# A change to a kernel

A Trainium2 kernel in Tile for eight cores. Each change is traced through the code before it is run; then its result is given, and at the end why.

## The inputs

From the reference program:

~~~python
kernel_name = 'mk_decoder_postln_d1_seqx_r4_d3e54d'
~~~

The reference program's inputs, by name, type and shape, before any split over the cores:

~~~text
x: bfloat16 [8, 256, 512]
ctx_2048: bfloat16 [8, 256, 512]
L0_attn_Wi: bfloat16 [512, 512]
L0_attn_Wf: bfloat16 [512, 512]
L0_attn_Wg: bfloat16 [512, 512]
L0_attn_w_norm: bfloat16 [512]
L0_attn_Wo: bfloat16 [512, 512]
L0_xattn_w: bfloat16 [512]
L0_xattn_u: bfloat16 [512]
L0_ffn_w_gate_up: bfloat16 [2816, 512]
L0_ffn_w_down: bfloat16 [512, 1408]
~~~

## The kernel

This version passes the check below.

~~~python
import concourse.bass as bass
import concourse.tile as tile
from concourse import mybir
BF = mybir.dt.bfloat16
FP16 = mybir.dt.float16
FP = mybir.dt.float32
ALU = mybir.AluOpType
ACT = mybir.ActivationFunctionType
AX = mybir.AxisListType
ALL = ("core_a", "core_b", "hbm")
NEG = -1.0e38
MAGIC = 1536.0
QMAX = 127.0
def input_shard_spec():
    return {
        "x": (ALL, None, None),
        "ctx_2048": (ALL, None, None),
        "L0_ffn_w_gate_up": (ALL, None),
        "L0_ffn_w_down": (ALL, None),
    }
def kernel(tc, ins, outs):
    nc = tc.nc
    x, ctx = ins["x"], ins["ctx_2048"]
    wi, wf, wg, wo = (ins["L0_attn_" + n] for n in ("Wi", "Wf", "Wg", "Wo"))
    wn, ww, wu = ins["L0_attn_w_norm"], ins["L0_xattn_w"], ins["L0_xattn_u"]
    w1, w2 = ins["L0_ffn_w_gate_up"], ins["L0_ffn_w_down"]
    out = outs[0]
    V, S, G, T = nc.vector, nc.scalar, nc.gpsimd, nc.tensor
    with (
        tc.sbuf_pool(name="const", bufs=1) as cp,
        tc.psum_pool(name="pmm", bufs=5) as pmm,
        tc.psum_pool(name="ptp", bufs=2) as ptp,
        tc.psum_pool(name="psm", bufs=1) as psm,
        tc.sbuf_pool(name="work", bufs=2) as wp,
    ):
        def rows(w):
            return w.rearrange("(t p) d -> p t d", p=128)
        xt = cp.tile([128, 2, 512], BF, name="xt")
        raw = {n: cp.tile([128, 4, 512], BF, name="raw" + n) for n in "figo"}
        w1r = cp.tile([128, 3, 512], BF, name="w1r")
        w2r = cp.tile([128, 768], BF, name="w2r")
        ct_ = cp.tile([128, 2, 512], BF, name="ct_")
        vec = cp.tile([12, 128], BF, name="vec")
        A, B = nc.sync.dma_start, nc.scalar.dma_start
        def half(nm, w, h):
            return dict(out=raw[nm][:, 2 * h : 2 * h + 2, :], in_=rows(w[h * 256 : (h + 1) * 256, :]))
        A(out=xt[:], in_=rows(x[0]))
        B(**half("f", wf, 0))
        A(**half("f", wf, 1))
        B(out=w1r[:, 0:2, :], in_=rows(w1[0:256, :]))
        A(out=w1r[0:96, 2, :], in_=w1[256:352, :])
        B(**half("i", wi, 0))
        A(**half("i", wi, 1))
        B(**half("g", wg, 0))
        A(**half("g", wg, 1))
        for k, w in enumerate((wn, ww, wu)):
            A(out=vec[4 * k : 4 * k + 4, :], in_=w[:].rearrange("(t p) -> t p", p=128))
        A(out=w2r[0:64, :], in_=w2[:, 0:768])
        A(out=w2r[64:128, 0:640], in_=w2[:, 768:1408])
        A(out=raw["o"][:], in_=rows(wo[:, :]))
        A(out=ct_[:], in_=rows(ctx[0]))
        ops = {}
        ORDER = ("PE", "ACT", "DVE", "POOL")
        class Op:
            pass
        def op(name, eng, ns, deps, fn, take=None, free=(), at=0):
            o = Op()
            o.name, o.eng, o.ns, o.fn, o.take, o.free, o.at = name, eng, ns, fn, take, free, at
            o.deps = [d for d in deps if d]
            ops[name] = o
        LAG = {"PE": 190, "ACT": 190, "DVE": 150, "POOL": 90}
        SLOTS = {"mm": 5, "tp": 2, "sm": 1}
        def plan():
            users, rank = {n: [] for n in ops}, {}
            for o in ops.values():
                for d in o.deps:
                    users[d].append(o.name)
            def path(n):
                if n not in rank:
                    o = ops[n]
                    rank[n] = o.ns + max(
                        (path(u) + (0 if o.eng == ops[u].eng == "PE" else LAG[o.eng]) for u in users[n]),
                        default=0,
                    )
                return rank[n]
            end, order = {}, []
            free_at = {e: 0 for e in ORDER}
            slots = {k: [0] * v for k, v in SLOTS.items()}
            readers, todo = {}, set(ops)
            for o in ops.values():
                for f in o.free:
                    readers.setdefault(f, set()).add(o.name)
            def ready(o):
                t = max(o.at, free_at[o.eng])
                for d in o.deps:
                    if d not in end:
                        return None
                    p = ops[d]
                    t = max(t, end[d] + (0 if p.eng == o.eng == "PE" else LAG[p.eng]))
                if o.take:
                    if not slots[o.take]:
                        return None
                    t = max(t, min(slots[o.take]))
                return t
            while todo:
                best = None
                for n in todo:
                    t = ready(ops[n])
                    if t is None:
                        continue
                    key = (t, -path(n), n)
                    if best is None or key < best:
                        best = key
                t, _, n = best
                o = ops[n]
                for m in todo:
                    p = ops[m]
                    if p.eng == o.eng and path(m) > path(n) + o.ns:
                        u = ready(p)
                        if u is not None and u < t + WAIT[o.eng] * o.ns and u + p.ns < t + o.ns + p.ns:
                            if u - t < WAIT[o.eng] * o.ns:
                                t, n, o = u, m, p
                todo.discard(n)
                if o.take:
                    slots[o.take].remove(min(slots[o.take]))
                end[n] = t + o.ns
                free_at[o.eng] = end[n]
                for f in o.free:
                    readers[f].discard(n)
                    if not readers[f]:
                        slots[ops[f].take].append(end[n] + 100)
                order.append((t, n))
            return sorted(order), end
        WAIT = {"PE": 0.3, "ACT": 0.3, "DVE": 0.3, "POOL": 0}
        t_ = {}
        def W2(name, tag, shape, dt):
            t_[name] = wp.tile(shape, dt, tag=tag, name=tag)
            return t_[name]
        def psum(pool, name, shape, dt):
            p = dict(mm=pmm, tp=ptp, sm=psm)[pool]
            t_[name] = p.tile(shape, dt, tag=pool, name=name.replace(".", "_"))
            return t_[name]
        def flat(a):
            return a.rearrange("p a b -> p (a b)")
        def tpose(dst_psum, src, idt):
            p = src.shape[0]
            T.transpose(dst_psum, src, idt[0:p, 0:p])
        def absmax(dst, src):
            V.tensor_reduce(dst, src, AX.X, ALU.max, apply_absolute_value=True)
        def ident(dt, name):
            i = cp.tile([128, 128], dt, name=name)
            G.memset(i[:], 1.0)
            G.affine_select(
                out=i[:], in_=i[:], compare_op=ALU.is_equal, fill=0.0,
                base=0, pattern=[[-1, 128]], channel_multiplier=1,
            )
            return i
        def const(shape, dt, name, value, eng=None):
            t = cp.tile(shape, dt, name=name)
            (eng or V).memset(t[:], value)
            return t
        warm = const([128, 512], BF, "warm", 0.0)
        idb = ident(BF, "idb")
        idh = ident(FP16, "idh")
        ones = const([128, 1], BF, "ones", 1.0)
        one1 = const([1, 1], BF, "one1", 1.0)
        mhalf = const([128, 1], FP, "mhalf", -0.5)
        c40 = const([128, 1], FP, "c40", 40.0)
        m3 = const([128, 3], FP, "m3", 1.0)
        V.memset(w2r[64:128, 640:768], 0.0)
        s3, r3 = (cp.tile([128, 3], FP, name=n) for n in ("s3", "r3"))
        s4, r4 = (cp.tile([128, 1], FP, name=n) for n in ("s4", "r4"))
        wh = cp.tile([128, 3, 512], FP16, name="wh")
        wh2 = cp.tile([128, 768], FP16, name="wh2")
        m4 = cp.tile([128, 1], BF, name="m4")
        m5a = cp.tile([1, 128], BF, name="m5a")
        m5 = cp.tile([1, 2, 64], BF, name="m5")
        xT = cp.tile([128, 4, 256], BF, name="xT")
        cT = cp.tile([128, 4, 256], BF, name="cT")
        vT = cp.tile([128, 12], FP, name="vT")
        nw = cp.tile([128, 4], FP, name="nw")
        uw = cp.tile([128, 4], FP, name="uw")
        WT = {nm: cp.tile([128, 4, 512], BF, name="wT" + nm) for nm in "fig"}
        WT["o"] = cp.tile([128, 4, 512], FP16, name="wTo")
        wsend = cp.tile([128, 2112], BF, name="wsend")
        wrecv = cp.tile([128, 8, 2112], BF, name="wrecv")
        orecv = [cp.tile([128, 8, 512], BF, name=f"orecv{c}") for c in range(2)]
        W = 130
        def scan_tiles(nm, dt0, dt1, dto):
            d0 = [None] * 2
            d1 = [None] * 2
            o = [None] * 2
            for c in range(2):
                d0[c] = cp.tile([128, 4, W], dt0, name=f"{nm}d0{c}") if dt0 else None
                d1[c] = cp.tile([128, 4, W], dt1, name=f"{nm}d1{c}")
                o[c] = cp.tile([128, 4 * W + 4], dto, name=f"{nm}o{c}")
                if dt0:
                    G.memset(d0[c][:, :, 0:2], 0.0)
                G.memset(d1[c][:, :, 0:2], NEG if nm == "o" else 0.0)
            return d0, d1, o
        hA, hB, hO = scan_tiles("h", FP, FP, FP16)
        _, oB, oO = scan_tiles("o", None, FP, FP)
        pA, pB, pO = scan_tiles("p", FP, BF, BF)
        _, qB, qO = scan_tiles("q", None, BF, BF)
        wcon = cp.tile([128, 4, W], FP, name="wcon")
        G.memset(wcon[:, :, 0:1], NEG)
        G.memset(wcon[:, :, 1:2], 0.0)
        def cur(o):
            return o[:, 1 : 1 + 4 * W].rearrange("p (a b) -> p a b", a=4)[:, :, 2:W]
        def prev(o):
            return o[:, 2 : 2 + 4 * W].rearrange("p (a b) -> p a b", a=4)[:, :, 0:128]
        def last(o):
            return o[:, 1 : 1 + 4 * W].rearrange("p (a b) -> p a b", a=4)[:, :, W - 1 : W]
        def scan(o, a, b, init, op0, op1):
            V.tensor_tensor_scan(o[:, 1 : 1 + 4 * W], flat(a[:]), flat(b[:]), init, op0, op1)
        def data(t):
            return t[:, :, 2:W]
        def turn(name, dep, at, src, dst, eng, cold):
            def tp():
                p = psum("tp", name + "p", [128, 4, 256], BF)
                for c in range(2):
                    for k in range(4):
                        tpose(p[:, k, c * 128 : (c + 1) * 128], src[:, c, k * 128 : (k + 1) * 128], idb)
            op(name + "p", "PE", 856 if cold else 530, dep, tp, take="tp", at=at)
            copy = V.tensor_copy if eng == "DVE" else S.copy
            op(name, eng, 598 if eng == "DVE" else 904, [name + "p"],
               lambda: copy(dst[:], t_[name + "p"][:]), free=(name + "p",))
        op("spin", "PE", 2135, [], lambda: spin(5), at=0)
        turn("xT", ["spin"], 2650, xt, xT, "DVE", True)
        turn("cT", [], 12500, ct_, cT, "ACT", False)
        def spin(n):
            p = psm.tile([128, 512], FP, tag="sm", name="spin")
            for _ in range(n):
                T.matmul(p[:], warm[:, 0:128], warm[:], start=True, stop=True)
        def wtrans(nm, h, at, eng):
            key = f"w{nm}{h}"
            def tp():
                p = psum("tp", key + "p", [128, 4, 256], BF)
                for e in range(2):
                    for k in range(4):
                        tpose(
                            p[:, k, e * 128 : (e + 1) * 128],
                            raw[nm][:, 2 * h + e, k * 128 : (k + 1) * 128], idb,
                        )
            copy = V.tensor_copy if eng == "DVE" else S.copy
            op(key + "p", "PE", 530, [], tp, take="tp", at=at)
            op(key, eng, 598 if eng == "DVE" else 904, [key + "p"],
               lambda: copy(WT[nm][:, :, h * 256 : (h + 1) * 256], t_[key + "p"][:]),
               free=(key + "p",))
        for nm, h, at, eng in (
            ("f", 0, 3400, "ACT"), ("f", 1, 4200, "ACT"), ("i", 0, 6150, "ACT"),
            ("i", 1, 6900, "DVE"), ("g", 0, 7750, "DVE"), ("g", 1, 8550, "ACT"),
        ):
            wtrans(nm, h, at, eng)
        def vecs():
            p = psum("sm", "pv", [128, 12], BF)
            tpose(p[:], vec[:], idb)
        op("pv", "PE", 60, [], vecs, take="sm", at=8800)
        op("vT", "DVE", 77, ["pv"], lambda: V.tensor_copy(vT[:], t_["pv"][:]), free=("pv",))
        op("nw", "DVE", 70, ["vT"], lambda: V.tensor_scalar(nw[:], vT[:, 0:4], -1.0, None, ALU.mult))
        def wcons():
            for k in range(4):
                G.tensor_copy(wcon[:, k, 2:W], vT[:, 4 + k : 5 + k].to_broadcast([128, 128]))
        def uws():
            G.tensor_tensor(uw[:], vT[:, 4:8], vT[:, 8:12], ALU.add)
            G.tensor_scalar(uw[:], uw[:], -1.0, 40.0, ALU.mult, ALU.add)
        op("wcon", "POOL", 920, ["vT"], wcons)
        op("uw", "POOL", 300, ["vT"], uws)
        def wo_tp(h):
            p = psum("tp", f"wo{h}p", [128, 2, 512], BF)
            for kk in range(2):
                for e in range(4):
                    k = 2 * h + kk
                    tpose(
                        p[:, kk, e * 128 : (e + 1) * 128],
                        raw["o"][:, e, k * 128 : (k + 1) * 128], idb,
                    )
        def wo_ev(h, kk, eng):
            k = 2 * h + kk
            src, dst = t_[f"wo{h}p"][:, kk, :], WT["o"][:, k, :]
            if eng == "DVE":
                V.tensor_scalar(dst, src, nw[:, k : k + 1], None, ALU.mult)
            else:
                S.activation(dst, src, ACT.Copy, scale=nw[:, k : k + 1])
        for h in range(2):
            op(f"wo{h}p", "PE", 530, ["nw"], lambda h=h: wo_tp(h), take="tp", at=10750)
            for kk, eng in enumerate(("DVE", "ACT")):
                op(f"wo{h}{kk}", eng, 392 if eng == "DVE" else 571, [f"wo{h}p", "nw"],
                   lambda h=h, kk=kk, eng=eng: wo_ev(h, kk, eng), free=(f"wo{h}p",))
        row3 = (128, 128, 96)
        def w1_int(t):
            r = row3[t]
            S.activation(
                wh[0:r, t, :], w1r[0:r, t, :], ACT.Copy, bias=MAGIC, scale=r3[0:r, t : t + 1]
            )
        def clip(a):
            V.tensor_scalar(a, a, MAGIC - QMAX, MAGIC + QMAX, ALU.max, ALU.min)
        def w1_deq(t):
            r = row3[t]
            V.tensor_scalar(
                w1r[0:r, t, :], wh[0:r, t, :], -MAGIC, s3[0:r, t : t + 1], ALU.add, ALU.mult
            )
        for t in range(3):
            op(f"wm{t}", "DVE", 602, [], lambda t=t: absmax(m3[0 : row3[t], t : t + 1], w1r[0 : row3[t], t, :]),
               at=(5050, 5050, 5350)[t])
            op(f"wr{t}", "ACT", 613, ["r3"], lambda t=t: w1_int(t))
            op(f"wc{t}", "DVE", 202, [f"wr{t}"], lambda t=t: clip(wh[0 : row3[t], t, :]))
            op(f"wd{t}", "DVE", 263, [f"wc{t}"], lambda t=t: w1_deq(t))
        op("s3", "DVE", 70, ["wm0", "wm1", "wm2"],
           lambda: V.tensor_scalar(s3[:], m3[:], 1.0 / QMAX, 1e-8, ALU.mult, ALU.max))
        op("r3", "DVE", 88, ["s3"], lambda: V.reciprocal(r3[:], s3[:]))
        def w1_tp(h):
            p = psum("tp", f"ws{h}p", [128, 2, 352], BF)
            for kk in range(2):
                k = 2 * h + kk
                for rt in range(3):
                    tpose(
                        p[:, kk, rt * 128 : rt * 128 + row3[rt]],
                        w1r[0 : row3[rt], rt, k * 128 : (k + 1) * 128], idb,
                    )
        for h in range(2):
            op(f"ws{h}p", "PE", 330, ["wd0", "wd1", "wd2"], lambda h=h: w1_tp(h), take="tp")
            op(f"ws{h}", "ACT", 638, [f"ws{h}p"],
               lambda h=h: S.copy(wsend[:, h * 704 : (h + 1) * 704], flat(t_[f"ws{h}p"][:])),
               free=(f"ws{h}p",))
        def w2_pm():
            p = psum("sm", "pm", [1, 128], BF)
            tpose(p[:], m4[:], idb)
        def w2_m5():
            V.tensor_tensor(
                m5[:], m5a[:, 0:64].unsqueeze(1).to_broadcast([1, 2, 64]),
                m5a[:, 64:128].unsqueeze(1).to_broadcast([1, 2, 64]), ALU.max,
            )
        def w2_pb():
            p = psum("sm", "pb", [128, 1], FP)
            T.matmul(p[:], flat(m5[:]), one1[:], start=True, stop=True)
        def w2_tp():
            p = psum("tp", "ws2p", [128, 6, 128], BF)
            for j in range(6):
                tpose(p[:, j, :], w2r[:, j * 128 : (j + 1) * 128], idb)
        op("m4", "DVE", 869, [], lambda: absmax(m4[:], w2r[:]), at=9150)
        op("pm", "PE", 66, ["m4"], w2_pm, take="sm")
        op("m5a", "ACT", 158, ["pm"], lambda: S.copy(m5a[:], t_["pm"][:]), free=("pm",))
        op("m5", "DVE", 135, ["m5a"], w2_m5)
        op("pb", "PE", 10, ["m5"], w2_pb, take="sm")
        op("s4", "DVE", 65, ["pb"],
           lambda: V.tensor_scalar(s4[:], t_["pb"][:], 1.0 / QMAX, 1e-8, ALU.mult, ALU.max), free=("pb",))
        op("r4", "DVE", 75, ["s4"], lambda: V.reciprocal(r4[:], s4[:]))
        op("wr3", "ACT", 827, ["r4"],
           lambda: S.activation(wh2[:], w2r[:], ACT.Copy, bias=MAGIC, scale=r4[:]))
        op("wc3", "DVE", 269, ["wr3"], lambda: clip(wh2[:]))
        op("wd3", "DVE", 329, ["wc3"],
           lambda: V.tensor_scalar(w2r[:], wh2[:], -MAGIC, s4[:], ALU.add, ALU.mult))
        op("ws2p", "PE", 330, ["wd3"], w2_tp, take="tp")
        op("ws2", "ACT", 638, ["ws2p"],
           lambda: S.copy(wsend[:, 1408:2112], flat(t_["ws2p"][:])[:, 0:704]), free=("ws2p",))
        def bcast():
            cc.remote_dma_broadcast_einops(
                wrecv[:], wsend[:], remote_sem=cc.sems[0], repeat="R p f -> S p R f"
            )
            cc.wait_inc(cc.sems[0], 16, acquire=[wrecv[:]])
        op("bc", "POOL", 10, ["ws0", "ws1", "ws2"], bcast)
        def ln_ops(pre, src, dep, dst, name, eng, free=()):
            small = [(n, [128, w]) for n, w in (("st", 6), ("mv", 2), ("t", 1), ("rs", 1), ("nb", 1))]
            def bn():
                for n, shape in small:
                    W2(pre + n, "l" + n, shape, FP)
                V.bn_stats(t_[pre + "st"][:], src())
            g = lambda n: t_[pre + n]
            op(pre + "bn", "DVE", 602, dep, bn)
            op(pre + "ag", "DVE", 75, [pre + "bn"], lambda: V.bn_aggr(g("mv")[:], g("st")[:]))
            op(pre + "tt", "DVE", 69, [pre + "ag"],
               lambda: V.tensor_scalar(g("t")[:], g("mv")[:, 1:2], 1e-5, None, ALU.add))
            op(pre + "pw", "POOL", 505, [pre + "tt"],
               lambda: G.tensor_tensor(g("rs")[:], g("t")[:], mhalf[:], ALU.pow))
            if eng == "DVE":
                op(name, "DVE", 720 if free else 456, [pre + "pw"],
                   lambda: V.tensor_scalar(dst(), src(), g("mv")[:, 0:1], g("rs")[:],
                                           ALU.subtract, ALU.mult), free=free)
            else:
                op(pre + "nb", "DVE", 70, [pre + "pw"],
                   lambda: V.scalar_tensor_tensor(g("nb")[:], g("mv")[:, 0:1], -1.0, g("rs")[:],
                                                  ALU.mult, ALU.mult))
                op(name, "ACT", 664 if free else 706, [pre + "nb"],
                   lambda: S.activation(dst(), src(), ACT.Identity, bias=g("nb")[:],
                                        scale=g("rs")[:]), free=free)
        def proj(c, nm, h):
            key = f"p{nm}{c}"
            if h == 0:
                psum("mm", key + "0", [128, 4, 128], FP)
            for e in (2 * h, 2 * h + 1):
                for k in range(4):
                    T.matmul(
                        t_[key + "0"][:, e, :], WT[nm][:, k, e * 128 : (e + 1) * 128],
                        xT[:, k, c * 128 : (c + 1) * 128],
                        start=(k == 0), stop=(k == 3),
                    )
        def gate(c, nm):
            src = t_[f"p{nm}{c}0"][:]
            if nm == "f":
                S.activation(data(hA[c]), src, ACT.Tanh, scale=0.5)
            elif nm == "i":
                S.activation(data(hB[c]), src, ACT.Silu)
            else:
                S.activation(W2(f"sg{c}", "sg", [128, 4, 128], FP16)[:], src, ACT.Silu)
        def hgrn(c):
            for nm in "fig":
                for h in range(2):
                    op(f"p{nm}{c}{h}", "PE", 480, ["xT", f"w{nm}{h}", f"p{nm}{c}0" if h else None],
                       lambda nm=nm, h=h: proj(c, nm, h), take=None if h else "mm")
                op(f"g{nm}{c}", "ACT", 478, [f"p{nm}{c}1", "table0"], lambda nm=nm: gate(c, nm),
                   free=(f"p{nm}{c}0",))
            op(f"hB{c}", "DVE", 602, [f"gf{c}", f"gi{c}"],
               lambda: V.scalar_tensor_tensor(
                   data(hB[c]), data(hA[c]), 1.0, data(hB[c]), ALU.subtract, ALU.mult))
            op(f"hA{c}", "DVE", 335, [f"hB{c}"],
               lambda: V.tensor_scalar(data(hA[c]), data(hA[c]), 0.5, 0.5, ALU.mult, ALU.add))
            if c:
                op("hc", "DVE", 71, ["hs0"], lambda: V.tensor_copy(hB[1][:, :, 1:2], last(hO[0])))
            op(f"hs{c}", "DVE", 1132, [f"hA{c}", f"hB{c}", "hc" if c else None],
               lambda: scan(hO[c], hA[c], hB[c], 0.0, ALU.mult, ALU.add))
            def xg():
                V.tensor_tensor(W2(f"xg{c}", "xg", [128, 4, 128], FP16)[:], cur(hO[c]), t_[f"sg{c}"][:], ALU.mult)
            op(f"xg{c}", "DVE", 335, [f"hs{c}", f"gg{c}"], xg)
            op(f"sq{c}", "ACT", 520, [f"xg{c}"],
               lambda: S.square(W2(f"sq{c}", "sq", [128, 4, 128], BF)[:], t_[f"xg{c}"][:]))
            def po():
                p = psum("mm", f"po{c}", [128, 512], FP)
                for e in range(4):
                    T.matmul(p[:], t_[f"xg{c}"][:, e, :], WT["o"][:, e, :], start=(e == 0), stop=(e == 3))
            def pvar():
                p = psum("sm", f"va{c}", [128, 1], FP)
                for e in range(4):
                    T.matmul(p[:], t_[f"sq{c}"][:, e, :], ones[:], start=(e == 0), stop=(e == 3))
            def tv():
                V.tensor_scalar(W2(f"tv{c}", "tv", [128, 1], FP)[:], t_[f"va{c}"][:], 1.0 / 512, 4e-5, ALU.mult, ALU.add)
            def rv():
                G.tensor_tensor(W2(f"rv{c}", "rv", [128, 1], FP)[:], t_[f"tv{c}"][:], mhalf[:], ALU.pow)
            def xp():
                V.scalar_tensor_tensor(
                    W2(f"xp{c}", "xp", [128, 512], FP)[:], t_[f"po{c}"][:], t_[f"rv{c}"][:], xt[:, c, :],
                    ALU.mult, ALU.add)
            op(f"po{c}", "PE", 900, [f"xg{c}"] + [f"wo{h}{k}" for h in range(2) for k in range(2)], po, take="mm")
            op(f"va{c}", "PE", 60, [f"sq{c}"], pvar, take="sm")
            op(f"tv{c}", "DVE", 65, [f"va{c}"], tv, free=(f"va{c}",))
            op(f"rv{c}", "POOL", 505, [f"tv{c}"], rv)
            op(f"xp{c}", "DVE", 663, [f"po{c}", f"rv{c}"], xp, free=(f"po{c}",))
            def dst():
                return W2(f"x1{c}", "x1", [128, 512], FP16)[:]
            ln_ops(f"a{c}", lambda: t_[f"xp{c}"][:], [f"xp{c}"], dst, f"x1{c}", "DVE")
        def wkv(c):
            F4 = [128, 4, 128]
            def pk():
                p = psum("tp", f"pk{c}", F4, FP16)
                for k in range(4):
                    tpose(p[:, k, :], t_[f"x1{c}"][:, k * 128 : (k + 1) * 128], idh)
            op(f"pk{c}", "PE", 260, [f"x1{c}"], pk, take="tp")
            op(f"kd{c}", "ACT", 478, [f"pk{c}"], lambda: S.copy(data(oB[c]), t_[f"pk{c}"][:]), free=(f"pk{c}",))
            if c:
                for n, b, o in (("o", oB, oO), ("q", qB, qO), ("p", pB, pO)):
                    op(n + "c", "DVE", 71, [n + "s0"], lambda b=b, o=o: V.tensor_copy(b[1][:, :, 1:2], last(o[0])))
            op(f"os{c}", "DVE", 1132, [f"kd{c}", "wcon", "oc" if c else None],
               lambda: scan(oO[c], oB[c], wcon, NEG, ALU.max, ALU.add))
            op(f"d{c}", "DVE", 602, [f"os{c}"],
               lambda: V.tensor_tensor(W2(f"d{c}", "d", F4, FP)[:], data(oB[c]), prev(oO[c]), ALU.subtract))
            op(f"ea{c}", "DVE", 335, [f"d{c}"],
               lambda: V.tensor_scalar(W2(f"ea{c}", "ea", F4, FP)[:], t_[f"d{c}"][:], 0.0, None, ALU.min))
            op(f"aa{c}", "ACT", 520, [f"d{c}"],
               lambda: S.activation(W2(f"aa{c}", "aa", F4, FP)[:], t_[f"d{c}"][:], ACT.Relu))
            def ra():
                r = W2(f"ra{c}", "ra", F4, FP)
                for k in range(4):
                    S.activation(r[:, k, :], t_[f"d{c}"][:, k, :], ACT.Relu, bias=uw[:, k : k + 1], scale=-1.0)
            op(f"ra{c}", "ACT", 1172, [f"d{c}", "uw"], ra)
            op(f"ed{c}", "ACT", 520, [f"ea{c}", "table1"],
               lambda: S.activation(data(qB[c]), t_[f"ea{c}"][:], ACT.Exp))
            op(f"A{c}", "ACT", 520, [f"aa{c}", "table1"],
               lambda: S.activation(data(pA[c]), t_[f"aa{c}"][:], ACT.Exp, scale=-1.0))
            op(f"rr{c}", "ACT", 613, [f"ra{c}", "table1"],
               lambda: S.activation(W2(f"rr{c}", "rr", F4, BF)[:], t_[f"ra{c}"][:], ACT.Exp, bias=c40[:], scale=-1.0))
            vv = cT[:, :, c * 128 : (c + 1) * 128]
            op(f"pB{c}", "DVE", 335, [f"ed{c}", "cT"],
               lambda: V.tensor_tensor(data(pB[c]), data(qB[c]), vv, ALU.mult))
            op(f"qs{c}", "DVE", 1132, [f"A{c}", f"ed{c}", "qc" if c else None],
               lambda: scan(qO[c], pA[c], qB[c], 0.0, ALU.mult, ALU.add))
            op(f"ps{c}", "DVE", 1132, [f"A{c}", f"pB{c}", "pc" if c else None],
               lambda: scan(pO[c], pA[c], pB[c], 0.0, ALU.mult, ALU.add))
            op(f"den{c}", "DVE", 335, [f"qs{c}", f"rr{c}"],
               lambda: V.tensor_tensor(W2(f"den{c}", "den", F4, BF)[:], prev(qO[c]), t_[f"rr{c}"][:], ALU.add))
            op(f"ld{c}", "ACT", 520, [f"den{c}", "table1"],
               lambda: S.activation(t_[f"ra{c}"][:], t_[f"den{c}"][:], ACT.Ln))
            op(f"rd{c}", "ACT", 520, [f"ld{c}", "table1"],
               lambda: S.activation(W2(f"rd{c}", "rd", F4, BF)[:], t_[f"ra{c}"][:], ACT.Exp, scale=-1.0))
            op(f"rvv{c}", "DVE", 335, [f"rr{c}", "cT"],
               lambda: V.tensor_tensor(W2(f"nu{c}", "nu", F4, BF)[:], t_[f"rr{c}"][:], vv, ALU.mult))
            op(f"nu{c}", "DVE", 335, [f"ps{c}", f"rvv{c}"],
               lambda: V.tensor_tensor(t_[f"nu{c}"][:], prev(pO[c]), t_[f"nu{c}"][:], ALU.add))
            op(f"y{c}", "DVE", 335, [f"nu{c}", f"rd{c}"],
               lambda: V.tensor_tensor(t_[f"nu{c}"][:], t_[f"nu{c}"][:], t_[f"rd{c}"][:], ALU.mult))
            def py():
                p = psum("mm", f"py{c}", [128, 512], FP)
                T.matmul(p[:], idh[:], t_[f"x1{c}"][:], start=True, stop=False)
                for k in range(4):
                    T.matmul(
                        p[:, k * 128 : (k + 1) * 128], t_[f"nu{c}"][:, k, :], idb[:],
                        start=False, stop=(k == 3),
                    )
            op(f"py{c}", "PE", 500, [f"y{c}"], py, take="mm")
            def dst():
                return W2(f"x2{c}", "x2", [128, 512], FP)[:]
            ln_ops(f"b{c}", lambda: t_[f"py{c}"][:], [f"py{c}"], dst, f"x2{c}", ("ACT", "DVE")[c],
                   free=(f"py{c}",))
        def w2col(k):
            return 1408 + 128 * (k % 6) + 64 * (k // 6)
        PARTS = ((0, 4), (4, 8), (8, 11))
        def ffn(c):
            g = lambda n: t_[n + str(c)]
            def am():
                for n in ("m", "sx", "rx", "er", "m2", "uh", "rh", "sh"):
                    W2(n + str(c), n, [128, 1], FP)
                W2(f"hm{c}", "hm", [128, 4], FP)
                absmax(g("m")[:], g("x2")[:])
            op(f"am{c}", "DVE", 602, [f"x2{c}"], am)
            op(f"sx{c}", "DVE", 69, [f"am{c}"],
               lambda: V.tensor_scalar(g("sx")[:], g("m")[:], 1.0 / QMAX, 1e-8, ALU.mult, ALU.max))
            op(f"rx{c}", "DVE", 75, [f"sx{c}"], lambda: V.reciprocal(g("rx")[:], g("sx")[:]))
            op(f"er{c}", "DVE", 69, [f"rx{c}"],
               lambda: V.tensor_scalar(g("er")[:], g("rx")[:], 1e-8, None, ALU.mult))
            op(f"qx{c}", "ACT", 613, [f"rx{c}"],
               lambda: S.activation(W2(f"qx{c}", "qx", [128, 512], FP16)[:], g("x2")[:], ACT.Copy,
                                    bias=MAGIC, scale=g("rx")[:]))
            op(f"qc{c}_", "DVE", 202, [f"qx{c}"], lambda: clip(g("qx")[:]))
            def pq():
                p = psum("tp", f"pq{c}", [128, 4, 128], FP16)
                for k in range(4):
                    tpose(p[:, k, :], g("qx")[:, k * 128 : (k + 1) * 128], idh)
            op(f"pq{c}", "PE", 260, [f"qc{c}_"], pq, take="tp")
            op(f"qT{c}", "DVE", 331, [f"pq{c}"],
               lambda: V.tensor_scalar(W2(f"qT{c}", "sq", [128, 4, 128], BF)[:], g("pq")[:], -MAGIC, None, ALU.add),
               free=(f"pq{c}",))
            def up(j, nm, r):
                p = psum("mm", f"{nm}{c}{j}", [128, 352], FP)
                for k in range(4):
                    T.matmul(
                        p[:], g("qT")[:, k, :], wrecv[:, r, k * 352 : (k + 1) * 352],
                        start=(k == 0), stop=(k == 3),
                    )
            def sl(j):
                S.activation(W2(f"sl{c}{j}", "sl", [128, 352], FP)[:], t_[f"G{c}{j}"][:], ACT.Silu, scale=g("sx")[:])
            def hh(j):
                if j == 0:
                    W2(f"h{c}", "h", [128, 1408], FP)
                V.tensor_tensor(g("h")[:, j * 352 : (j + 1) * 352], t_[f"sl{c}{j}"][:], t_[f"U{c}{j}"][:], ALU.mult)
            for j in range(4):
                op(f"G{c}{j}", "PE", 640, [f"qT{c}", "arrive"], lambda j=j: up(j, "G", j), take="mm")
                op(f"U{c}{j}", "PE", 640, [f"qT{c}", "arrive", f"G{c}{j}"], lambda j=j: up(j, "U", 4 + j), take="mm")
                op(f"sl{c}{j}", "ACT", 438, [f"G{c}{j}", "table2"], lambda j=j: sl(j), free=(f"G{c}{j}",))
                op(f"h{c}{j}", "DVE", 435, [f"sl{c}{j}", f"U{c}{j}", f"h{c}0" if j else None],
                   lambda j=j: hh(j), free=(f"U{c}{j}",))
                op(f"hm{c}{j}", "DVE", 435, [f"h{c}{j}"],
                   lambda j=j: absmax(g("hm")[:, j : j + 1], g("h")[:, j * 352 : (j + 1) * 352]))
            op(f"m2{c}", "DVE", 73, [f"hm{c}{j}" for j in range(4)],
               lambda: V.tensor_reduce(g("m2")[:], g("hm")[:], AX.X, ALU.max))
            op(f"uh{c}", "DVE", 130, [f"m2{c}", f"er{c}"],
               lambda: V.tensor_scalar(g("uh")[:], g("m2")[:], 1.0 / QMAX, g("er")[:], ALU.mult, ALU.max))
            op(f"rh{c}", "DVE", 75, [f"uh{c}"], lambda: V.reciprocal(g("rh")[:], g("uh")[:]))
            op(f"sh{c}", "DVE", 130, [f"uh{c}"],
               lambda: V.tensor_scalar(g("sh")[:], g("uh")[:], g("sx")[:], None, ALU.mult))
            def rounded(n):
                lo, hi = PARTS[n]
                q = W2(f"qh{c}{n}", f"qh{n}", [128, (hi - lo) * 128], FP16)[:]
                src = g("h")[:, lo * 128 : hi * 128]
                if n == 1:
                    V.tensor_scalar(q, src, g("rh")[:], MAGIC, ALU.mult, ALU.add)
                else:
                    S.activation(q, src, ACT.Copy, bias=MAGIC, scale=g("rh")[:])
            def ph(n):
                lo, hi = PARTS[n]
                p = psum("tp", f"ph{c}{n}", [128, hi - lo, 128], FP16)
                for k in range(hi - lo):
                    tpose(p[:, k, :], t_[f"qh{c}{n}"][:, k * 128 : (k + 1) * 128], idh)
            def ev(n):
                lo, hi = PARTS[n]
                d = W2(f"hT{c}{n}", f"hT{n}", [128, hi - lo, 128], BF)[:]
                if n == 1:
                    S.activation(d, t_[f"ph{c}{n}"][:], ACT.Copy, bias=-MAGIC)
                else:
                    V.tensor_scalar(d, t_[f"ph{c}{n}"][:], -MAGIC, None, ALU.add)
            def pd(n):
                lo, hi = PARTS[n]
                if n == 1:
                    psum("mm", f"pd{c}1", [128, 512], FP)
                for k in range(lo, hi):
                    T.matmul(
                        t_[f"pd{c}1"][:].rearrange("p (r o) -> p r o", r=8), t_[f"hT{c}{n}"][:, k - lo, :],
                        wrecv[:, :, w2col(k) : w2col(k) + 64],
                        start=(k == 4), stop=(k == 10),
                    )
            for n in range(3):
                eng = "DVE" if n == 1 else "ACT"
                op(f"rq{c}{n}", eng, (613, 396, 507)[n], [f"rh{c}"], lambda n=n: rounded(n))
                op(f"cl{c}{n}", "DVE", (202, 202, 169)[n], [f"rq{c}{n}"], lambda n=n: clip(t_[f"qh{c}{n}"][:]))
                op(f"ph{c}{n}", "PE", 260, [f"cl{c}{n}"], lambda n=n: ph(n), take="tp")
                op(f"ev{c}{n}", "ACT" if n == 1 else "DVE", (331, 478, 265)[n], [f"ph{c}{n}"],
                   lambda n=n: ev(n), free=(f"ph{c}{n}",))
            op(f"pd{c}1", "PE", 900, [f"ev{c}1", "arrive"], lambda: pd(1), take="mm")
            op(f"pd{c}0", "PE", 900, [f"ev{c}0", f"pd{c}1"], lambda: pd(0))
            op(f"pd{c}2", "PE", 680, [f"ev{c}2", f"pd{c}0"], lambda: pd(2))
            op(f"xf{c}", "DVE", 663, [f"pd{c}2", f"sh{c}"],
               lambda: V.scalar_tensor_tensor(
                   W2(f"xf{c}", "xp", [128, 512], FP)[:], t_[f"pd{c}1"][:], g("sh")[:], g("x2")[:],
                   ALU.mult, ALU.add), free=(f"pd{c}1",))
            def dst():
                return W2(f"o{c}", "o", [128, 512], BF)[:]
            ln_ops(f"c{c}", lambda: t_[f"xf{c}"][:], [f"xf{c}"], dst, f"o{c}", ("ACT", "DVE")[c])
            def gather():
                cc.remote_dma_broadcast_einops(
                    orecv[c][:], t_[f"o{c}"][:], remote_sem=cc.sems[1 + c], repeat="R p f -> S p R f"
                )
                cc.wait_inc(cc.sems[1 + c], 16, acquire=[orecv[c][:]])
                nc.sync.dma_start(
                    out=out[:, c * 128 : (c + 1) * 128, :].rearrange("b p d -> p b d"),
                    in_=orecv[c][:],
                )
            op(f"send{c}", "POOL", 10 if c == 0 else 8000, [f"o{c}"], gather)
        op("table0", "ACT", 1283, [], lambda: S.preload_act_table_set("silu_and_others"))
        hgrn(0)
        hgrn(1)
        op("table1", "ACT", 1283, [f"g{n}{c}" for n in "fig" for c in range(2)],
           lambda: S.preload_act_table_set("natural_log_exp_and_others"))
        wkv(0)
        wkv(1)
        op("table2", "ACT", 1283, ["rd0", "rd1"], lambda: S.preload_act_table_set("silu_and_others"))
        op("arrive", "ARR", 13400, ["bc"], lambda: None)
        ffn(0)
        ffn(1)
        LAG["ARR"] = 0
        ORDER = ORDER + ("ARR",)
        WAIT["ARR"] = 0
        order, end = plan()
        busy = 0
        print("PLAN"); [print(int(t),o.eng,n) for t,n in order for o in [ops[n]]]
        with tc.collective(
            replica_groups=[list(range(8))],
            shared_outs=[wrecv[:], orecv[0][:], orecv[1][:]], sems=3,
        ) as cc:
            with tc.manual_schedule(engines={
                mybir.EngineType.PE, mybir.EngineType.Activation, mybir.EngineType.DVE,
                mybir.EngineType.Pool,
            }):
                for t, n in order:
                    o = ops[n]
                    if o.eng == "PE":
                        idle = t - busy
                        if n != "spin" and idle > 700 and t > 14000:
                            spin(int(0.55 * idle / 213))
                        busy = t + o.ns
                    o.fn()
~~~

## The check

Each version is built for the chip and then run in the instruction-level simulator with its race detector on. The run must end, and the outputs must be finite and agree with the reference within bounds. A version can fail by a data race, a semaphore race, a deadlock, NaN or inf, wrong values, a read of memory that it has not written, or a refusal by the build. The simulator fills memory that was never written with NaN and refuses most reads of bytes that still belong to an earlier tile. Tile gives a tile its slot at its first write; tiles of one tag take their slots in the order in which the code first writes them, while other ready work may be reordered; a deadlock over slots is found when the kernel is built.

## Change 1, to the kernel above

~~~diff
--- before.py
+++ after.py
@@ -63,13 +63,13 @@
         ORDER = ("PE", "ACT", "DVE", "POOL")
         class Op:
             pass
-        def op(name, eng, ns, deps, fn, take=None, free=(), at=0):
+        def op(name, eng, ns, deps, fn, take=None, free=(), at=0, two=1):
             o = Op()
             o.name, o.eng, o.ns, o.fn, o.take, o.free, o.at = name, eng, ns, fn, take, free, at
-            o.deps = [d for d in deps if d]
+            o.deps, o.two = [d for d in deps if d], two
             ops[name] = o
         LAG = {"PE": 190, "ACT": 190, "DVE": 150, "POOL": 90}
-        SLOTS = {"mm": 5, "tp": 2, "sm": 1}
+        SLOTS = {"mm": 5, "tp": 2, "sl": 2}
         def plan():
             users, rank = {n: [] for n in ops}, {}
             for o in ops.values():
@@ -98,9 +98,9 @@
                     p = ops[d]
                     t = max(t, end[d] + (0 if p.eng == o.eng == "PE" else LAG[p.eng]))
                 if o.take:
-                    if not slots[o.take]:
+                    if len(slots[o.take]) < o.two:
                         return None
-                    t = max(t, min(slots[o.take]))
+                    t = max(t, sorted(slots[o.take])[o.two - 1])
                 return t
             while todo:
                 best = None
@@ -121,14 +121,14 @@
                             if u - t < WAIT[o.eng] * o.ns:
                                 t, n, o = u, m, p
                 todo.discard(n)
-                if o.take:
+                for _ in range(o.two if o.take else 0):
                     slots[o.take].remove(min(slots[o.take]))
                 end[n] = t + o.ns
                 free_at[o.eng] = end[n]
                 for f in o.free:
                     readers[f].discard(n)
                     if not readers[f]:
-                        slots[ops[f].take].append(end[n] + 100)
+                        slots[ops[f].take or "mm"].append(end[n] + 100)
                 order.append((t, n))
             return sorted(order), end
         WAIT = {"PE": 0.3, "ACT": 0.3, "DVE": 0.3, "POOL": 0}
@@ -138,8 +138,11 @@
             return t_[name]
         def psum(pool, name, shape, dt):
             p = dict(mm=pmm, tp=ptp, sm=psm)[pool]
-            t_[name] = p.tile(shape, dt, tag=pool, name=name.replace(".", "_"))
+            t_[name] = p.tile(shape, dt, tag=name if pool == "sm" else pool, name=name)
             return t_[name]
+        smt = psm.tile([128, 512], FP, name="smt")
+        spun, va, pb = smt[:, 0:256], [smt[:, 256:257], smt[:, 272:273]], smt[:, 288:289]
+        pv, pm = smt[:, 304:316], smt[0:1, 384:512]
         def flat(a):
             return a.rearrange("p a b -> p (a b)")
         def tpose(dst_psum, src, idt):
@@ -159,7 +162,7 @@
             t = cp.tile(shape, dt, name=name)
             (eng or V).memset(t[:], value)
             return t
-        warm = const([128, 512], BF, "warm", 0.0)
+        warm = const([128, 256], BF, "warm", 0.0)
         idb = ident(BF, "idb")
         idh = ident(FP16, "idh")
         ones = const([128, 1], BF, "ones", 1.0)
@@ -225,13 +228,12 @@
             copy = V.tensor_copy if eng == "DVE" else S.copy
             op(name, eng, 598 if eng == "DVE" else 904, [name + "p"],
                lambda: copy(dst[:], t_[name + "p"][:]), free=(name + "p",))
-        op("spin", "PE", 2135, [], lambda: spin(5), at=0)
+        op("spin", "PE", 2135, [], lambda: spin(10), at=0)
         turn("xT", ["spin"], 2650, xt, xT, "DVE", True)
         turn("cT", [], 12500, ct_, cT, "ACT", False)
         def spin(n):
-            p = psm.tile([128, 512], FP, tag="sm", name="spin")
             for _ in range(n):
-                T.matmul(p[:], warm[:, 0:128], warm[:], start=True, stop=True)
+                T.matmul(spun, warm[:, 0:128], warm[:], start=True, stop=True)
         def wtrans(nm, h, at, eng):
             key = f"w{nm}{h}"
             def tp():
@@ -253,10 +255,9 @@
         ):
             wtrans(nm, h, at, eng)
         def vecs():
-            p = psum("sm", "pv", [128, 12], BF)
-            tpose(p[:], vec[:], idb)
-        op("pv", "PE", 60, [], vecs, take="sm", at=8800)
-        op("vT", "DVE", 77, ["pv"], lambda: V.tensor_copy(vT[:], t_["pv"][:]), free=("pv",))
+            T.matmul(pv, vec[:], idb[0:12, 0:12], start=True, stop=True)
+        op("pv", "PE", 60, [], vecs, at=8800)
+        op("vT", "DVE", 77, ["pv"], lambda: V.tensor_copy(vT[:], pv))
         op("nw", "DVE", 70, ["vT"], lambda: V.tensor_scalar(nw[:], vT[:, 0:4], -1.0, None, ALU.mult))
         def wcons():
             for k in range(4):
@@ -324,27 +325,25 @@
                lambda h=h: S.copy(wsend[:, h * 704 : (h + 1) * 704], flat(t_[f"ws{h}p"][:])),
                free=(f"ws{h}p",))
         def w2_pm():
-            p = psum("sm", "pm", [1, 128], BF)
-            tpose(p[:], m4[:], idb)
+            T.matmul(pm, m4[:], idb[:], start=True, stop=True)
         def w2_m5():
             V.tensor_tensor(
                 m5[:], m5a[:, 0:64].unsqueeze(1).to_broadcast([1, 2, 64]),
                 m5a[:, 64:128].unsqueeze(1).to_broadcast([1, 2, 64]), ALU.max,
             )
         def w2_pb():
-            p = psum("sm", "pb", [128, 1], FP)
-            T.matmul(p[:], flat(m5[:]), one1[:], start=True, stop=True)
+            T.matmul(pb, flat(m5[:]), one1[:], start=True, stop=True)
         def w2_tp():
             p = psum("tp", "ws2p", [128, 6, 128], BF)
             for j in range(6):
                 tpose(p[:, j, :], w2r[:, j * 128 : (j + 1) * 128], idb)
         op("m4", "DVE", 869, [], lambda: absmax(m4[:], w2r[:]), at=9150)
-        op("pm", "PE", 66, ["m4"], w2_pm, take="sm")
-        op("m5a", "ACT", 158, ["pm"], lambda: S.copy(m5a[:], t_["pm"][:]), free=("pm",))
+        op("pm", "PE", 66, ["m4"], w2_pm)
+        op("m5a", "ACT", 158, ["pm"], lambda: S.copy(m5a[:], pm))
         op("m5", "DVE", 135, ["m5a"], w2_m5)
-        op("pb", "PE", 10, ["m5"], w2_pb, take="sm")
+        op("pb", "PE", 10, ["m5"], w2_pb)
         op("s4", "DVE", 65, ["pb"],
-           lambda: V.tensor_scalar(s4[:], t_["pb"][:], 1.0 / QMAX, 1e-8, ALU.mult, ALU.max), free=("pb",))
+           lambda: V.tensor_scalar(s4[:], pb, 1.0 / QMAX, 1e-8, ALU.mult, ALU.max))
         op("r4", "DVE", 75, ["s4"], lambda: V.reciprocal(r4[:], s4[:]))
         op("wr3", "ACT", 827, ["r4"],
            lambda: S.activation(wh2[:], w2r[:], ACT.Copy, bias=MAGIC, scale=r4[:]))
@@ -429,11 +428,10 @@
                 for e in range(4):
                     T.matmul(p[:], t_[f"xg{c}"][:, e, :], WT["o"][:, e, :], start=(e == 0), stop=(e == 3))
             def pvar():
-                p = psum("sm", f"va{c}", [128, 1], FP)
                 for e in range(4):
-                    T.matmul(p[:], t_[f"sq{c}"][:, e, :], ones[:], start=(e == 0), stop=(e == 3))
+                    T.matmul(va[c], t_[f"sq{c}"][:, e, :], ones[:], start=(e == 0), stop=(e == 3))
             def tv():
-                V.tensor_scalar(W2(f"tv{c}", "tv", [128, 1], FP)[:], t_[f"va{c}"][:], 1.0 / 512, 4e-5, ALU.mult, ALU.add)
+                V.tensor_scalar(W2(f"tv{c}", "tv", [128, 1], FP)[:], va[c], 1.0 / 512, 4e-5, ALU.mult, ALU.add)
             def rv():
                 G.tensor_tensor(W2(f"rv{c}", "rv", [128, 1], FP)[:], t_[f"tv{c}"][:], mhalf[:], ALU.pow)
             def xp():
@@ -441,8 +439,8 @@
                     W2(f"xp{c}", "xp", [128, 512], FP)[:], t_[f"po{c}"][:], t_[f"rv{c}"][:], xt[:, c, :],
                     ALU.mult, ALU.add)
             op(f"po{c}", "PE", 900, [f"xg{c}"] + [f"wo{h}{k}" for h in range(2) for k in range(2)], po, take="mm")
-            op(f"va{c}", "PE", 60, [f"sq{c}"], pvar, take="sm")
-            op(f"tv{c}", "DVE", 65, [f"va{c}"], tv, free=(f"va{c}",))
+            op(f"va{c}", "PE", 60, [f"sq{c}"], pvar)
+            op(f"tv{c}", "DVE", 65, [f"va{c}"], tv)
             op(f"rv{c}", "POOL", 505, [f"tv{c}"], rv)
             op(f"xp{c}", "DVE", 663, [f"po{c}", f"rv{c}"], xp, free=(f"po{c}",))
             def dst():
@@ -539,7 +537,10 @@
                lambda: V.tensor_scalar(W2(f"qT{c}", "sq", [128, 4, 128], BF)[:], g("pq")[:], -MAGIC, None, ALU.add),
                free=(f"pq{c}",))
             def up(j, nm, r):
-                p = psum("mm", f"{nm}{c}{j}", [128, 352], FP)
+                if nm == "G":
+                    psum("mm", f"U{c}{j}", [128, 352], FP)
+                    psum("mm", f"G{c}{j}", [128, 352], FP)
+                p = t_[f"{nm}{c}{j}"]
                 for k in range(4):
                     T.matmul(
                         p[:], g("qT")[:, k, :], wrecv[:, r, k * 352 : (k + 1) * 352],
@@ -552,11 +553,11 @@
                     W2(f"h{c}", "h", [128, 1408], FP)
                 V.tensor_tensor(g("h")[:, j * 352 : (j + 1) * 352], t_[f"sl{c}{j}"][:], t_[f"U{c}{j}"][:], ALU.mult)
             for j in range(4):
-                op(f"G{c}{j}", "PE", 640, [f"qT{c}", "arrive"], lambda j=j: up(j, "G", j), take="mm")
-                op(f"U{c}{j}", "PE", 640, [f"qT{c}", "arrive", f"G{c}{j}"], lambda j=j: up(j, "U", 4 + j), take="mm")
-                op(f"sl{c}{j}", "ACT", 438, [f"G{c}{j}", "table2"], lambda j=j: sl(j), free=(f"G{c}{j}",))
+                op(f"G{c}{j}", "PE", 640, [f"qT{c}", "arrive"], lambda j=j: up(j, "G", j), take="mm", two=2)
+                op(f"U{c}{j}", "PE", 640, [f"qT{c}", "arrive", f"G{c}{j}"], lambda j=j: up(j, "U", 4 + j))
+                op(f"sl{c}{j}", "ACT", 438, [f"G{c}{j}", "table2"], lambda j=j: sl(j), take="sl", free=(f"G{c}{j}",))
                 op(f"h{c}{j}", "DVE", 435, [f"sl{c}{j}", f"U{c}{j}", f"h{c}0" if j else None],
-                   lambda j=j: hh(j), free=(f"U{c}{j}",))
+                   lambda j=j: hh(j), free=(f"U{c}{j}", f"sl{c}{j}"))
                 op(f"hm{c}{j}", "DVE", 435, [f"h{c}{j}"],
                    lambda j=j: absmax(g("hm")[:, j : j + 1], g("h")[:, j * 352 : (j + 1) * 352]))
             op(f"m2{c}", "DVE", 73, [f"hm{c}{j}" for j in range(4)],
@@ -622,7 +623,7 @@
                     out=out[:, c * 128 : (c + 1) * 128, :].rearrange("b p d -> p b d"),
                     in_=orecv[c][:],
                 )
-            op(f"send{c}", "POOL", 10 if c == 0 else 8000, [f"o{c}"], gather)
+            op(f"send{c}", "POOL", 10, [f"o{c}"], gather)
         op("table0", "ACT", 1283, [], lambda: S.preload_act_table_set("silu_and_others"))
         hgrn(0)
         hgrn(1)
@@ -639,7 +640,6 @@
         WAIT["ARR"] = 0
         order, end = plan()
         busy = 0
-        print("PLAN"); [print(int(t),o.eng,n) for t,n in order for o in [ops[n]]]
         with tc.collective(
             replica_groups=[list(range(8))],
             shared_outs=[wrecv[:], orecv[0][:], orecv[1][:]], sems=3,
@@ -653,6 +653,6 @@
                     if o.eng == "PE":
                         idle = t - busy
                         if n != "spin" and idle > 700 and t > 14000:
-                            spin(int(0.55 * idle / 213))
+                            spin(int(0.55 * idle / 107))
                         busy = t + o.ns
                     o.fn()
~~~

### Trace

1. The diff, in order.
- `op` gains `two=1`, stored as `o.two`. `SLOTS` drops `"sm"` and adds `"sl": 2`.
- `ready` and the take loop count `o.two` slots. A freed op without `take` returns its slot to `"mm"`.
- `psum` picks its tag differently for pool `"sm"`. One tile `smt` [128,512] FP in `psm` is cut into `spun` 0:256, `va` 256 and 272, `pb` 288, `pv` 304:316 and `pm` row 0, 384:512.
- `warm` shrinks to [128,256]; `spin(5)` becomes `spin(10)` into `spun`.
- `vecs` and `w2_pm` become matmuls with the identity; `w2_pb` and `pvar` write slices of `smt`. Takes and frees of `"sm"` go.
- `up` makes the U and G tiles together; G takes two "mm" slots and U none; `sl` takes an "sl" slot that `h` frees.
- `send1` is planned as 10 ns, not 8000. The print goes. The filler spin count divides by 107.

2. Planner names. Is any `take="sm"` or freed "sm" name left to raise a KeyError? The ops `pv`, `pm`, `pb`, `va0` and `va1` all lose their take, and `vT`, `m5a`, `s4` and `tv` lose their free. The new freed names without a take are only `U{c}{j}`, which map to "mm". `sl{c}{j}` maps to "sl". Nothing dangles.

3. Slot counts. "mm" starts as five zeros. G00 needs `sorted(...)[1]`, removes two and leaves 3. G01 leaves 1. G02 needs two and returns None until `sl00` gives back one and `h00` another. Two taken, two returned, for all j up to 3. `po`, `py` and `pd` take one each and are freed by `xp`, `x2` and `xf`.

4. Can the planner run dry, so that `best` is None? With two pairs held, `U` needs no slot and can always follow its G. `sl00` needs `table2`, which needs `rd0` and `rd1`. Those reach back to `x11` and `po1`, and the fifth slot remains for a single taker. `h{c}{j}` depends on `h{c}0`, so two "sl" slots held by j=1 and j=2 before j=0 would jam. G{c}0 has the longer path because `h{c}0` precedes the other h ops; G{c}0 is planned first, and `sl{c}0` also outranks its siblings. No jam follows.

5. Real slots under tag "mm". `up("G")` calls `tile()` for U before G. Does that reverse the slots? A slot is given at the first write: G's matmuls come first and U's later. Between them another first write may fall, but the plan already holds U's slot from G's time, so real occupancy never exceeds planned occupancy. Each freeing reader ended 100 ns before the taker's planned time, so it stands earlier in the emitted order. A taker therefore waits only on earlier instructions.

6. The `sl` SBUF tag has bufs=2, which matches `SLOTS["sl"]`. sl02 is emitted after h00 or h01. Other shared tags: "sq" serves `sq0`, `sq1`, `qT0`, `qT1`, and `qT0` depends through x1 on `va0`, the reader of sq0. "xp" serves `xp` then `xf`, with x1 between. The `l*` tags serve a, b, c norms, each depending on the previous norm of its chunk. The changed priority of chunk 1 cannot bring these into a cycle.

7. The shared bank. `smt` is 512 × 4 = 2048 bytes, one bank; 5 + 2 + 1 = 8 banks as before. The slices do not overlap: 0–255, 256, 272, 288, 304–315, 384–511.

8. Written bits. Each `start=True` in `smt` clears the bits of the whole 2 KiB bank on the 32-partition quadrants its output touches, as the Trainium skill's PSUM page states. Does this break a sum? Only `pvar` accumulates over several matmuls: e=0 starts and e=1..3 add, emitted back to back within one op on PE, whose order is manual. No spin can fall between. `spun`, `pv`, `pm` and `pb` matmuls each start alone. A later spin clears bits but not data, so `tv` still reads the sum in column 256 or 272.

9. Bank collisions. A filler spin may now be emitted between `va0` and `tv0`, where formerly the planner kept the slot apart. Does PE write the bank while DVE reads it? The accesses are to one tile, and Tile's tracker orders same-bank pairs of two engines within a tensor even for disjoint columns. So a spin after `tv` waits for it, and a `tv` emitted after a spin waits for the spin. ACT reading `pm` against DVE reading `pv` or `pb` is ordered likewise. All such waits point backward in the emitted order, so no cycle forms.

10. Two PE writes from different row tiles into one bank would escape that ordering. `pv` has K=12 and `pb` K=1, both starting at partition 0; spins, `va` and `pm` have K=128. All include row group 0, so no pair uses disjoint row tiles. `pv` (planned from 8800) also stands among transposes into `ptp`, and filler spins need t > 14000.

11. New operands. `pv`: lhsT `vec` [12,128], rhs `idb[0:12,0:12]`, output [128,12], which is vec transposed, exact in fp32; all 12 rows come from three DMAs. `pm`: lhsT `m4` [128,1], rhs `idb` [128,128], output [1,128]. `m5a` rounds bf16-valued fp32 back to bf16 exactly. `pb`: [1,128] by [1,1] gives [128,1]. All operands are bf16 and outputs fp32. `spun`: rhs [128,256] of a memset tile matches its 256 columns.

12. First writes and reads. Each of `vT`, `m5a`, `s4` and `tv` depends on its writer, so each slice is written before it is read. `spun` is never read.

13. `send1` at 10 ns changes only the plan. The three semaphores and their waits stay, and all eight cores run one order, so a Pool wait in `send0` cannot block a peer's matching send. The filler count for idle > 700 is at least int(3.6) = 3.

14. Weighing. No certain fault was found. The riskiest new access is the filler spin into `smt` beside DVE reads of `va`; the single tile `smt = psm.tile(...)` puts both under same-bank ordering. The second risk is pair slots, closed by `two=2` on G. The forecast is a pass.

Verdict before the run: it passes the check (chance of passing: 80 in 100).

### Result

The version passed the check.

## Why change 1 passed

A near version deadlocked:

~~~text
concourse.bass_interp.DeadlockException: Deadlock detected!
Tile sl_866 (needed by I-867, InstActivation from kernel.py::547) is waiting for a slot of tag 'sl' (without tag= or offset=, a tile's tag is its name) of pool 'work' (bufs=2); all of that tag's slots are held by sl_852, sl_859.
Tile U10_897 (needed by I-898, InstMatmult from kernel.py::542) is waiting for a slot of tag 'mm' of pool 'pmm' (bufs=5); all of that tag's slots are held by G02_854, G03_861, G11_875, G12_882, G13_890.
If the tiles on a line above must be live at the same time, raise bufs= for their tag or give some of them another tag.
[cut]
~~~

From that version to this one:

~~~diff
--- before.py
+++ after.py
@@ -64,11 +64,11 @@
         class Op:
             pass
-        def op(name, eng, ns, deps, fn, take=None, free=(), at=0):
+        def op(name, eng, ns, deps, fn, take=None, free=(), at=0, two=1):
             o = Op()
             o.name, o.eng, o.ns, o.fn, o.take, o.free, o.at = name, eng, ns, fn, take, free, at
-            o.deps = [d for d in deps if d]
+            o.deps, o.two = [d for d in deps if d], two
             ops[name] = o
         LAG = {"PE": 190, "ACT": 190, "DVE": 150, "POOL": 90}
-        SLOTS = {"mm": 5, "tp": 2}
+        SLOTS = {"mm": 5, "tp": 2, "sl": 2}
         def plan():
             users, rank = {n: [] for n in ops}, {}
@@ -99,7 +99,7 @@
                     t = max(t, end[d] + (0 if p.eng == o.eng == "PE" else LAG[p.eng]))
                 if o.take:
-                    if not slots[o.take]:
+                    if len(slots[o.take]) < o.two:
                         return None
-                    t = max(t, min(slots[o.take]))
+                    t = max(t, sorted(slots[o.take])[o.two - 1])
                 return t
             while todo:
@@ -122,5 +122,5 @@
                                 t, n, o = u, m, p
                 todo.discard(n)
-                if o.take:
+                for _ in range(o.two if o.take else 0):
                     slots[o.take].remove(min(slots[o.take]))
                 end[n] = t + o.ns
@@ -129,5 +129,5 @@
                     readers[f].discard(n)
                     if not readers[f]:
-                        slots[ops[f].take].append(end[n] + 100)
+                        slots[ops[f].take or "mm"].append(end[n] + 100)
                 order.append((t, n))
             return sorted(order), end
@@ -538,5 +538,8 @@
                free=(f"pq{c}",))
             def up(j, nm, r):
-                p = psum("mm", f"{nm}{c}{j}", [128, 352], FP)
+                if nm == "G":
+                    psum("mm", f"U{c}{j}", [128, 352], FP)
+                    psum("mm", f"G{c}{j}", [128, 352], FP)
+                p = t_[f"{nm}{c}{j}"]
                 for k in range(4):
                     T.matmul(
@@ -551,9 +554,9 @@
                 V.tensor_tensor(g("h")[:, j * 352 : (j + 1) * 352], t_[f"sl{c}{j}"][:], t_[f"U{c}{j}"][:], ALU.mult)
             for j in range(4):
-                op(f"G{c}{j}", "PE", 640, [f"qT{c}", "arrive"], lambda j=j: up(j, "G", j), take="mm")
-                op(f"U{c}{j}", "PE", 640, [f"qT{c}", "arrive", f"G{c}{j}"], lambda j=j: up(j, "U", 4 + j), take="mm")
-                op(f"sl{c}{j}", "ACT", 438, [f"G{c}{j}", "table2"], lambda j=j: sl(j), free=(f"G{c}{j}",))
+                op(f"G{c}{j}", "PE", 640, [f"qT{c}", "arrive"], lambda j=j: up(j, "G", j), take="mm", two=2)
+                op(f"U{c}{j}", "PE", 640, [f"qT{c}", "arrive", f"G{c}{j}"], lambda j=j: up(j, "U", 4 + j))
+                op(f"sl{c}{j}", "ACT", 438, [f"G{c}{j}", "table2"], lambda j=j: sl(j), take="sl", free=(f"G{c}{j}",))
                 op(f"h{c}{j}", "DVE", 435, [f"sl{c}{j}", f"U{c}{j}", f"h{c}0" if j else None],
-                   lambda j=j: hh(j), free=(f"U{c}{j}",))
+                   lambda j=j: hh(j), free=(f"U{c}{j}", f"sl{c}{j}"))
                 op(f"hm{c}{j}", "DVE", 435, [f"h{c}{j}"],
                    lambda j=j: absmax(g("hm")[:, j : j + 1], g("h")[:, j * 352 : (j + 1) * 352]))
~~~

The weakest place is the two-resource hold in the feed-forward: a `G` tile is freed only by `sl`, an `sl` buffer only by `h`, and `h` also needs `U`.

The near version's planner took one "mm" slot for each of `G` and `U` and did not model tag `sl` (bufs=2). Its message shows the cycle: `U10_897` waits while G02, G03, G11, G12 and G13 hold all five slots, and `sl_866` waits on `sl_852` and `sl_859`. `U10` is emitted after `G10`, and G10 is not among the holders, so `sl10` has already read it; the result of `sl10` is kept until `h10`, which needs `U10`, so it is one of those two.

Here `take="mm", two=2` on `G` reserves the partner's slot, so at most two whole pairs are held and `U` never competes. `"sl": 2`, `take="sl"` and the `free` on `h` make the plan respect the buffers. A taker's planned time is at least 100 ns after the freeing op's end, and emission is sorted by time, so each reuse waits on earlier work. The rule comes from the code and the message.

The merged PSUM bank holds because all its slices belong to one `smt` tile, so Tile orders accesses by different engines.

On a chip. No chip run of this version is shown, and a pass in the simulator leaves that open.

The trace in hindsight. The forecast was right. Steps 3 to 5 decided it: 5, 3, 1 free slots recount correctly, and whole pairs cannot exceed two.
Step 3 is false in that G02 waits for both `sl00` and `h00`: one slot is still free, so the one that `sl00` gives back already makes two, and G02 can start while U00 is held.
Step 9 is false in "formerly the planner kept the slot apart": the old filler `spin` had no planned take; its own `psm` tile, tag "sm", bufs=1, kept it apart.
Step 13 is false in "a Pool wait in `send0`": `cc.wait_inc` without `block_collective` executes nothing and makes later accesses to the acquired buffer wait.
Step 6 asserts rather than traces that changed priorities leave the other tags safe; the pass settles that for this build. Filler count 0.55·700/107 = 3.6, so 3, is right.

To carry over. When a hand planner emits in-order engine work over pooled tiles, check that it models every tag that can block, and reserves together the slots of tiles consumed together.
